# A change to a kernel

A Trainium2 kernel in raw Bass. Each change is traced through the code before it is run; then its result is given, and at the end why.

## The inputs

From the reference program:

~~~python
kernel_name = 'mk_gnn_ffn_d1_gnn_r8_0b0455'
~~~

The reference program's inputs, by name, type and shape:

~~~text
x: float32 [1250, 768]
src: int32 [20000]
dst: int32 [20000]
L0_gnn_W_fc: float32 [64, 64]
L0_gnn_attn_l: float32 [12, 64]
L0_gnn_attn_r: float32 [12, 64]
L0_gnn_W_res: float32 [64, 64]
L0_ffn_gate_w: float32 [32, 768]
L0_ffn_W1: float32 [32, 768, 256]
L0_ffn_b1: float32 [32, 256]
L0_ffn_W2: float32 [32, 256, 256]
L0_ffn_b2: float32 [32, 256]
L0_ffn_W3: float32 [32, 256, 256]
L0_ffn_b3: float32 [32, 256]
L0_ffn_Wl: float32 [32, 256, 768]
L0_ffn_bl: float32 [32, 768]
~~~

## The kernel

This version passes the check below. Parts that the changes do not touch are left out, as marked.

~~~python
from contextlib import ExitStack
import concourse.bass as bass
from concourse import mybir
ALU = mybir.AluOpType
ACT = mybir.ActivationFunctionType
AX = mybir.AxisListType
F32 = mybir.dt.float32
BF16 = mybir.dt.bfloat16
F16 = mybir.dt.float16
I32 = mybir.dt.int32
U32 = mybir.dt.uint32
RMAX = bass.bass_isa.ReduceOp.max
P = 128
SLOPE = 0.2
LN_EPS = 1e-5
GSIZE = 2
WIN = 48
CRING = 8
WSTEP = CRING // GSIZE
WRING = 2
SRING = 4
ACAST = 6
BIAS1 = 4
NEG = 4
WSLOTS = 4
MAX_RANGE = 80.0
MAX_COUNT = 256.0
FAR = 8192.0
class Chain:
    def __init__(self, eng, sem):
        self.eng, self.sem, self.n = eng, sem, 0
    def link(self, ins):
        ins.then_inc(self.sem, 1)
        self.n = self.n + 1
        self.eng.wait_ge(self.sem, self.n)
def at_col(a, i):
    return a[:, i:i + 1] if isinstance(i, int) else a[:, bass.ds(i, 1)]
def at_mid(a, i):
    return a[:, i] if isinstance(i, int) else a[:, bass.ds(i, 1)].squeeze(1)
def run(eng, n, body, chain=None, links=0, first=False):
    n0 = chain.n if chain else 0
    if first:
        body(0, False)
    with eng.Fori(int(first), n - 1) as q:
        if chain:
            chain.n = n0 + q * links
        body(q, False)
    if chain:
        chain.n = n0 + (n - 1) * links
    body(n - 1, True)
def gnn_moe_kernel(nc, x, src, dst, W_fc, attn_l, attn_r, W_res, gate_w,
                   W1, b1, W2, b2, W3, b3, Wl, bl, out, h2_dram, y_dram, res_dram):
    N, F = x.shape
    H, D = attn_l.shape
    E = src.shape[0]
    NX, _, HID = W1.shape
    NT = -(-N // P)
    NP = NT * P
    LAST = N - (NT - 1) * P
    C6 = F // P
    HC = HID // P
    ET = E // P
    EREM = E - ET * P
    ETP = 160
    ET1 = ETP - P
    NG = ETP // GSIZE
    CW = NP + WIN
    KW = NT * WIN
    D1 = D + 1
    ITS = [(0, NT // 2), (NT // 2, NT)]
    PART = NT // 2 * P
    MORE = -(-N // WIN)
    OT = 2 * N // P
    assert NT == 10 and F == 768 and H == 12 and D == 64 and NX == 32 and HID == 256
    with ExitStack() as ctx:
        def sb(name, shape, dt=F32):
            return ctx.enter_context(nc.sbuf_tensor(name, shape, dt))
        def sem(name):
            return ctx.enter_context(nc.semaphore(name))
        banks = [ctx.enter_context(nc.psum_tensor(f"bank{i}", [P, 512], F32)) for i in range(6)]
        duo = ctx.enter_context(nc.psum_tensor("duo", [P, 2, 512], F32))
        ft = sb("ft", [P, NT * H * D1])
# ... lines 83 to 85 left out
        agg = sb("agg", [P, NT * H * D1])
# ... lines 87 to 109 left out
        base = c_mem[:, 0:NT * F].rearrange("p (t f) -> p t f", t=NT)
        def bias_bank(t, i):
            return banks[(1 + 2 * (t % 3) + i) % 6][:, 0:F // 2]
        wslot = [w_mem[:, :], cbf_mem[:, 0:16 * HID], xp_mem[:, 0:16 * HID],
                 c_mem[:, NT * F:NT * F + 16 * HID]]
        w1s = [w[:, 0:C6 * HID].rearrange("p (c m) -> p c m", c=C6) for w in wslot]
        w2s = [w[:, 6 * HID:8 * HID].rearrange("p (c m) -> p c m", c=HC) for w in wslot]
        w3s = [w[:, 8 * HID:10 * HID].rearrange("p (c m) -> p c m", c=HC) for w in wslot]
        wls = [w[:, 10 * HID:16 * HID].rearrange("p (c m) -> p c m", c=HC) for w in wslot]
        xg = [ft[:, F * i:F * (i + 1)] for i in range(2)]
        xgT = [ft[:, F * (2 + i):F * (3 + i)].rearrange("p (c n) -> p c n", c=C6) for i in range(2)]
        ys = [ft[:, F * (4 + i):F * (5 + i)] for i in range(2)]
        hid = [[ft[:, F * 6 + HID * (3 * i + k):F * 6 + HID * (3 * i + k + 1)]
                .rearrange("p (c n) -> p c n", c=HC) for i in range(2)] for k in range(3)]
        YR = 4
        ypair = [agg[:, 2 * F * i:2 * F * (i + 1)] for i in range(YR)]
        xres = [[ft[:, F * (4 + 2 * k + i):F * (5 + 2 * k + i)] for i in range(2)] for k in range(2)]
        def carve(mem, at_float, shape, dt=F32, parts=P):
            n = 1
            for d in shape:
                n *= d
            a = mem[0:parts, at_float:at_float + n]
            if dt != F32:
                a = a.bitcast(dt)
            if len(shape) > 1:
                names = "abcd"[:len(shape)]
                a = a.rearrange(f"p ({' '.join(names)}) -> p {' '.join(names)}",
                                **{c: d for c, d in zip(names[:-1], shape)})
            return a
# ... lines 139 to 146 left out
        bdn = carve(agg, o, [2, P])
        bd = carve(agg, o + 2 * P, [2, P])
        at = carve(agg, o + 4 * P, [C6, 2 * H])
        bda = carve(agg, o + 4 * P + C6 * 2 * H, [C6, 2 * H])
        pen2 = carve(xp_mem, CRING * (P + KW) // 2 + 4 * P, [ETP])
        gate_n = carve(w_mem, 0, [F], parts=NX)
        bn = carve(w_mem, F, [3, HID], parts=NX)
        o = 16 * HID
        mk = carve(cbf_mem, o, [NT, 2, NX])
        o += NT * 2 * NX
        lg, ex, rk, gm = [carve(cbf_mem, o + NT * NX * i, [NT, NX]) for i in range(4)]
        sla = carve(xp_mem, 16 * HID, [4, P])
        o = 16 * HID + 4 * P
        msum, macc = [carve(xp_mem, o + NT * NX // 2 * i, [NT * NX // 2])
                      .bitcast(BF16).rearrange("p (t n) -> p t n", t=NT) for i in range(2)]
        slb = carve(ft, 8 * F, [NT, 2, 2, NX])
        rkm = carve(ft, 8 * F + NT * 4 * NX, [NT, NX])
        c_in = cbf_mem[:, 3 * NP:4 * NP].rearrange("p (t n) -> p t n", t=NT)
        c_row, none_row, e_row, p_row = [cbf_mem[:, i * NP:(i + 1) * NP] for i in range(4)]
        p_t = cbf_mem[:, 4 * NP:5 * NP].rearrange("p (t n) -> p t n", t=NT)
        o = 2 * F
        ov_a = carve(agg, 0, [P])
        ov_b = carve(agg, P, [2, OT])
        ov_v = carve(agg, 2 * P, [2, OT])
        ov_f = carve(agg, 3 * P, [OT])
        ov_s, ov_g = [carve(agg, 3 * P + 32 * i, [OT], I32) for i in (1, 2)]
        ov_rank_i, ov_hi_i, ov_lo_i = [carve(agg, 4 * P + 128 + 32 * i, [NT, 2], I32) for i in range(3)]
        ov_hi, ov_lo, ov_ge, ov_base = [carve(agg, 4 * P + 224 + 32 * i, [NT, 2]) for i in range(4)]
        ov_n, ov_first, ov_end = [carve(agg, 7 * P + 32 * i, [NX]) for i in range(3)]
        ov_ni = carve(agg, 7 * P + 96, [NX], I32)
        ov_tab = carve(agg, 8 * P, [OT, NX])
        ov_tab2 = carve(agg, 8 * P + OT * NX, [OT, NX])
        ov_ex = carve(agg, 8 * P + 2 * OT * NX, [OT])
        ov_exi = carve(agg, 8 * P + 2 * OT * NX + 32, [OT], I32)
        ov_m = carve(agg, 8 * P + 2 * OT * NX + 64, [NT, NX])
        iota_o = carve(agg, 8 * P + 2 * OT * NX + 64 + NT * NX, [OT])
        ident = sb("ident", [P, P])
        ones_f = sb("ones_f", [P, P])
        ones_b = sb("ones_b", [P, P], BF16)
        before = sb("before", [P, P], BF16)
# ... lines 187 to 232 left out
        ex1 = sb("ex1", [P, NT])
        pr = sb("pr", [P, 2, NT])
        psum_pr = sb("psum_pr", [P, NT])
        wk = sb("wk", [P, NT, 2])
        rank = sb("rank", [P, NT, 2])
        slot_v = sb("slot_v", [P, 2, NX])
        slot_f = sb("slot_f", [P, NX])
        slot_s = sb("slot_s", [P, NX], I32)
        slot_g = sb("slot_g", [P, NX], I32)
        gi = [sb(f"gi{i}", [P, 1], I32) for i in range(2)]
        so = [sb(f"so{i}", [P, 1], I32) for i in range(2)]
        (const_ready, pool_chain, dve_chain, edges_zeroed, edges_in, gnnw_zeroed, gnnw_in, small_in,
         edges_float, edges_turned, lo_ready, lo_spread, key_ready, oha_ready, ohb_ready, window_done,
         window_added, counts_ready, bd_turned, bd_ready, bda_done, bda_ready, var1_ready, sd1_ready, var2_ready, sd2_ready, h_ready, h_turned, hT_ready,
         ft_done, ft_ready, res_copied, red_ready, allr_ready, fa_ready, e_made, e_ready, a2_turned, a2T_ready,
         small_turned, smallT_ready, a2m_ready, a2_spread, a2b_ready, compared, mask_ready, x_made, hi_ready,
         rest_made, mid_ready, xp_ready, sums_done, t2_ready, sums_added, x1_ready, h2_ready, h2_turned,
         h2T_ready, logits_done, logits_read, ex_in, ex_lg, ex_made, ex_ready, m_ready, rank_done, gm_ready, gm_turned,
         gmT_ready, sl_ready, slots_done, slots_ready, bias_done, base_ready, xg_zeroed, xg_turned, xgT_a,
         xgT_d, l1_done, g1_ready, l2_done, g2_ready, l3_done, z_ready, l4a_done, l4_done, ya_ready,
         yd_ready, gathers_begun, scatters_begun, neg_ready, ft_free, rden_ready, scaled, maxed, maxed_index, counts_added, counts_zeroed, const2_ready, far_ready, far_all_ready, flag1_ready, more_step, flag2_ready, wide_step, attention_done, rank_max_ready, rank_all_ready, flag3_ready, extra_step, ex_in_w, ex_in_x, ex_out,
         sum_ready, out_done) = [sem(n) for n in (
             "const_ready pool_chain dve_chain edges_zeroed edges_in gnnw_zeroed gnnw_in small_in "
             "edges_float edges_turned lo_ready lo_spread key_ready oha_ready ohb_ready window_done "
# ... lines 257 to 260 left out
             "h2T_ready logits_done logits_read ex_in ex_lg ex_made ex_ready m_ready rank_done gm_ready gm_turned "
             "gmT_ready sl_ready slots_done slots_ready bias_done base_ready xg_zeroed xg_turned xgT_a "
             "xgT_d l1_done g1_ready l2_done g2_ready l3_done z_ready l4a_done l4_done ya_ready "
             "yd_ready gathers_begun scatters_begun neg_ready ft_free rden_ready scaled maxed maxed_index counts_added counts_zeroed const2_ready far_ready far_all_ready flag1_ready more_step flag2_ready wide_step attention_done rank_max_ready rank_all_ready flag3_ready extra_step ex_in_w ex_in_x ex_out "
             "sum_ready out_done").split()]
        x_in = [sem(f"x_in{i}") for i in range(2)]
        res_out = [sem(f"res_out{i}") for i in range(2)]
        xr_in = [sem(f"xr_in{i}") for i in range(2)]
        h2_out = [sem(f"h2_out{i}") for i in range(2)]
        w_in = [sem(f"w_in{i}") for i in range(WSLOTS)]
        xg_in = [sem(f"xg_in{i}") for i in range(2)]
        y_out = [sem(f"y_out{i}") for i in range(2)]
        ypair_in = [sem(f"ypair_in{i}") for i in range(YR)]
        MK = 8 + 5 * NG
        WH = 17
        W0, WT = 4, 6 + WH * H
        XS = 58
        X0, XK = XS + 4 * 2 * NT + 5, 20
        block = ctx.enter_context(nc.Block())
        def rows(t):
            return LAST if t == NT - 1 else P
        def chunks(a, c):
            n = a.shape[-1] // P
            return a.rearrange("p (q c) -> p c q", c=n)[:, c, :]
        @block.sync
        def _(sp):
# ... lines 287 to 309 left out
            for t in range(2, NT + 3):
# ... lines 311 to 313 left out
                if t >= 3:
                    u = t - 3
                    sp.wait_ge(res_copied, 3 * (u + 1))
                    sp.dma_start(res_dram[u * P:(u + 1) * P, :], rt[u % 2]).then_inc(res_out[u % 2], 16)
            def load_expert(e, s):
                for tile, w in ((w1s, W1), (w2s, W2), (w3s, W3), (wls, Wl)):
                    w_e = w[e] if isinstance(e, int) else w[bass.ds(e, 1), :, :].squeeze(0)
                    sp.dma_start(tile[s].rearrange("p c m -> p (c m)"),
                                 w_e.rearrange("(p c) m -> p (c m)", p=P)).then_inc(w_in[s], 16)
            sp.wait_ge(smallT_ready, 2)
            load_expert(0, 0)
            for i in range(2):
                sp.wait_ge(res_out[i], 16 * (NT // 2))
            sp.wait_ge(ft_free, 1)
            for t in range(NT + 1):
                if t == 2:
                    sp.wait_ge(attention_done, 1)
                if t >= 2:
                    sp.wait_ge(x1_ready, t - 1)
                if t < NT:
                    sp.dma_start(xres[0][t % 2][0:rows(t), :], x[t * P:t * P + rows(t), :])\
                        .then_inc(xr_in[t % 2], 16)
                    sp.dma_start(xres[1][t % 2], res_dram[t * P:(t + 1) * P, :]).then_inc(xr_in[t % 2], 16)
                if t in (3, 5, 7):
                    load_expert(t // 2, t // 2)
                if t >= 2:
                    sp.wait_ge(h2_ready, t - 1)
                    sp.dma_start(h2_dram[(t - 2) * P:(t - 1) * P, :], xg[t % 2]).then_inc(h2_out[t % 2], 16)
            sp.wait_ge(h2_ready, NT)
            sp.dma_start(h2_dram[(NT - 1) * P:NT * P, :], xg[1]).then_inc(h2_out[1], 16)
            with sp.Fori(1, NX // WSLOTS) as q:
                for s in range(WSLOTS):
                    sp.wait_ge(l4_done, q * WSLOTS + (s + 1 - WSLOTS))
                    load_expert(q * WSLOTS + s, s)
            sp.wait_ge(flag3_ready, 1)
            with sp.If(sp.value_load(flags[0:1, 2:3]) > 0):
                with sp.Fori(0, OT) as j:
                    sp.wait_ge(extra_step, j * XK + (X0 + 1))
                    e = sp.snap(sp.value_load(at_col(ov_exi[0:1, :], j)), min_val=0, max_val=NX - 1)
                    for tile, w in ((w1s, W1), (w2s, W2), (w3s, W3), (wls, Wl)):
# ... lines 354 to 357 left out
            for i in range(2):
                sp.wait_ge(y_out[i], 16 * (NX // 2))
            for t in range(NT + YR - 1):
                if t < NT:
                    if t >= YR:
                        sp.wait_ge(sum_ready, t - YR + 1)
                    sp.dma_start(ypair[t % YR][0:rows(t), :],
                                 y_dram[2 * t * P:2 * (t * P + rows(t)), :]
                                 .rearrange("(p k) f -> p (k f)", k=2)).then_inc(ypair_in[t % YR], 16)
                u = t - (YR - 1)
                if u >= 0:
# ... lines 369 to 372 left out
        def _(pool):
# ... lines 374 to 409 left out
            def parts(h, s):
                pool.wait_ge(xp_ready, h + 1)
                for b in range(2):
                    g.tensor_tensor(x12[:, :, b, :], at_mid(ft4.rearrange("p t h e -> p h t e"), h),
                                    at_mid(e12[:, b].rearrange("p t h -> p h t"), h).unsqueeze(2)
                                    .broadcast_to([P, NT, D1]), ALU.mult).then_inc(x_made, 1)
                pool.wait_ge(hi_ready, h + 1)
                g.tensor_tensor(x12, x12, xp[s][:, :, 0], ALU.subtract).then_inc(rest_made, 1)
                pool.wait_ge(mid_ready, h + 1)
                g.tensor_tensor(xp[s][:, :, 2], x12, xp[s][:, :, 1], ALU.subtract).then_inc(xp_ready, 1)
# ... lines 420 to 429 left out
            pool.sem_inc(ft_free, 1)
            pool.wait_ge(rden_ready, 1)
            with pool.Fori(0, NT) as t:
                g.tensor_tensor(at_mid(base, t).rearrange("p (h e) -> p h e", h=H), at_mid(agg4, t)[:, :, 0:D],
                                at_mid(rden, t).unsqueeze(2).broadcast_to([P, H, D]), ALU.mult)\
                    .then_inc(scaled, 1)
            for i in range(2):
                pool.wait_ge(h2_out[i], 16 * (NT // 2))
            pool.wait_ge(h2_turned, 2 + NT)
            for i in range(2):
                g.memset(xg[i], 0.0).then_inc(xg_zeroed, 1)
            pool.wait_ge(xg_zeroed, 2)
            pool.wait_ge(slots_ready, 1)
            token_bound = pool.to_reg(NP - 1)
            row_bound = pool.to_reg(2 * NP - 1)
            def gather(e, b):
                ch.link(g.tensor_copy(gi[b][:, :], at_col(slot_g, e)))
                pool.sem_inc(gathers_begun, 1)
                g.indirect_dma_start(xg[b], None, h2_dram, bass.IndirectOffsetOnAxis(gi[b][:, 0:1], 0),
                                     bounds_check=token_bound, oob_is_err=False).then_inc(xg_in[b], 16)
            def scatter(e, b):
                ch.link(g.tensor_copy(so[b][:, :], at_col(slot_s, e)))
                pool.wait_ge(ya_ready, e + 1)
                pool.wait_ge(yd_ready, e + 1)
                pool.sem_inc(scatters_begun, 1)
                g.indirect_dma_start(y_dram, bass.IndirectOffsetOnAxis(so[b][:, 0:1], 0), ys[b], None,
                                     bounds_check=row_bound, oob_is_err=False).then_inc(y_out[b], 16)
            gather(0, 0)
            gather(1, 1)
            def pair(q, last):
                for b in range(2):
                    e = q * 2 + b
                    if not last:
                        pool.wait_ge(xg_turned, e + 1)
                        gather(e + 2, b)
                    pool.wait_ge(y_out[b], q * 16)
                    scatter(e, b)
            pool.wait_ge(rank_max_ready, 1)
            g.partition_all_reduce(rank_all[:, :], rank_max[:, :], P, RMAX).then_inc(rank_all_ready, 1)
            run(pool, NX // 2, pair, ch, 4, first=True)
            pool.wait_ge(flag3_ready, 1)
            with pool.If(pool.value_load(flags[0:1, 2:3]) > 0):
                g.iota(iota_o, pattern=[[1, OT]], base=0, channel_multiplier=0,
                       allow_small_or_imprecise_dtypes=True).then_inc(extra_step, 1)
                pool.wait_ge(y_out[0], NX // 2 * 16)
                with pool.Fori(0, OT) as j:
                    pool.wait_ge(extra_step, j * XK + (X0 + 1))
                    g.tensor_copy(gi[0][:, :], at_col(ov_g, j)).then_inc(extra_step, 1)
                    pool.wait_ge(extra_step, j * XK + (X0 + 2))
                    g.tensor_copy(so[0][:, :], at_col(ov_s, j)).then_inc(extra_step, 1)
                    pool.wait_ge(extra_step, j * XK + (X0 + 3))
                    pool.sem_inc(gathers_begun, 1)
                    g.indirect_dma_start(xg[0], None, h2_dram, bass.IndirectOffsetOnAxis(gi[0][:, 0:1], 0),
                                         bounds_check=token_bound, oob_is_err=False).then_inc(ex_in_x, 16)
                    pool.wait_ge(extra_step, j * XK + (X0 + XK - 1))
# ... lines 485 to 490 left out
        def _(dve):
# ... lines 492 to 530 left out
            def one_hot_rows(q, part):
                n = CRING // 2
                r0 = part * n
                dve.wait_ge(window_done, q * WSTEP + (part + 1) * (WSTEP // 2))
                v.tensor_tensor(oha[:, r0:r0 + n, :], iota_p[:, :].unsqueeze(1).broadcast_to([P, n, P]),
                                (jp_h[:, q * CRING + r0:q * CRING + r0 + n] if isinstance(q, int) else
                                 jp_h[:, bass.ds(q * CRING + r0, n)]).unsqueeze(2).broadcast_to([P, n, P]),
                                ALU.is_equal).then_inc(oha_ready, n)
            def one_hot_columns(q, part, i):
                r = part * CRING // 2 + i
                v.tensor_scalar(ohb[:, r, :], iota_k[:, :], at_col(key, q * CRING + r), None,
                                ALU.is_equal).then_inc(ohb_ready, 1)
            def add_window(q, part, i):
                w = part * WSTEP // 2 + i
                gq = q * WSTEP + w
                lo = dve.value_load(at_col(lo_int[0:1, :], gq), min_val=0, max_val=N - 1)
                dve.wait_ge(window_done, gq + (WSTEP + 1))
                dve.wait_ge(window_added, gq + WRING)
                v.tensor_tensor(c32[:, :, bass.ds(lo, WIN)], c32[:, :, bass.ds(lo, WIN)],
                                banks[w % WRING][:, 0:KW].rearrange("p (t n) -> p t n", t=NT), ALU.add)\
                    .then_inc(window_added, 1)
            def windows(q, last):
                for part in range(2):
                    q1, p1 = (q, 1) if part == 0 else (q + 1, 0)
# ... lines 555 to 565 left out
            def norm(t, xin, hout, var_ready, sd_ready, done, meanwhile=None):
                for i in range(2):
                    link(v.bn_stats(bns[:, i, :], xin[:, i * F // 2:(i + 1) * F // 2]))
                dve.wait_ge(done, t)
                link(v.bn_aggr(mv[:, :], bns[:, :, :]))
                v.tensor_scalar(ve[:, :], mv[:, 1:2], LN_EPS, None, ALU.add).then_inc(var_ready, 1)
                if meanwhile:
                    meanwhile()
                dve.wait_ge(sd_ready, t + 1)
                link(v.reciprocal(rstd[:, :], sd[:, :]))
                v.tensor_scalar(hout, xin, mv[:, 0:1], rstd[:, 0:1], ALU.subtract, ALU.mult).then_inc(done, 1)
            def norm1(t, s, q):
                dve.wait_ge(x_in[s], q * 16 + 16)
                dve.wait_ge(h_turned, t + 1)
                norm(t, xt[s], ht[s], var1_ready, sd1_ready, h_ready)
            def copy_sums(t):
                s = t % 2
                if t >= 2:
                    dve.wait_ge(res_out[s], t // 2 * 16)
                dve.wait_ge(ft_done, t * 2 + 2)
                v.tensor_copy(rt[s][:, 0:512], banks[4][:, :]).then_inc(res_copied, 1)
                v.tensor_copy(rt[s][:, 512:F], banks[5][:, 0:F - 512]).then_inc(res_copied, 1)
                v.tensor_copy(a12[:, t], banks[5][:, 256:256 + 2 * H]).then_inc(res_copied, 1)
# ... lines 589 to 593 left out
            QT = ETP // CRING // NT
# ... lines 595 to 687 left out
            def add_sum(h, s, t):
                r = (s * NT + t) % SRING
                dve.wait_ge(t2_ready, h * NT + (t + 1))
                v.scalar_tensor_tensor(at_mid(agg4[:, t], h), banks[r][:, 0:D1], at_col(f12[:, 0, t, :], h),
                                       t2[:, r, :], ALU.mult, ALU.subtract).then_inc(sums_added, 1)
            def heads(hh, last):
                for s in range(2):
                    h = hh * 2 + s
                    masks(h, 1, lambda t: add_sum(h, s, t))
                    if last and s == 1:
                        for t in range(NT // 2, NT):
                            add_sum(h, s, t)
                    else:
                        masks(h + 1, 0, lambda t: add_sum(h, s, NT // 2 + t))
# ... lines 702 to 753 left out
            def x1_norm(t, s, q):
                bt = at_mid(base, t)
                dve.wait_ge(xr_in[s], q * 32 + 32)
                dve.wait_ge(scaled, t + 1)
                link(v.tensor_tensor(bt, bt, xres[1][s], ALU.add))
                v.scalar_tensor_tensor(bt, bt, 0.0, xres[0][s], ALU.max, ALU.add).then_inc(x1_ready, 1)
                dve.wait_ge(x1_ready, t + 1)
                dve.wait_ge(h2_turned, t + 1)
                dve.wait_ge(h2_out[s], q * 16)
                norm(t, bt, xg[s], var2_ready, sd2_ready, h2_ready,
                     (lambda: largest(t - 2)) if t >= 2 else None)
            def largest(t):
                dve.wait_ge(logits_read, t + 1)
                v.max(mx8[:, t, :], lg[:, t, :]).then_inc(maxed, 1)
                dve.wait_ge(maxed, t + 1)
                v.max_index(ix8[:, t, :], mx8[:, t, :], lg[:, t, :]).then_inc(maxed_index, 1)
# ... lines 770 to 794 left out
            for k in range(2):
# ... lines 796 to 799 left out
                link(v.tensor_tensor(slb[:, :, k, 1, :], mk[:, :, k, :],
                                     wk[:, :, k:k + 1].broadcast_to([P, NT, NX]), ALU.mult))
            v.tensor_tensor(gm[:, :, :], slb[:, :, 0, 1, :], slb[:, :, 1, 1, :], ALU.add).then_inc(gm_ready, 1)
            dve.wait_ge(rank_done, 2)
            link(v.tensor_copy(n_all[:, :], banks[4][:, 0:NX]))
# ... lines 805 to 824 left out
            def add_biases(ts):
                for t in ts:
                    dve.wait_ge(bias_done, t + 1)
                    for i in range(2):
                        v.tensor_tensor(base[:, t, i * F // 2:(i + 1) * F // 2],
                                        base[:, t, i * F // 2:(i + 1) * F // 2], bias_bank(t, i), ALU.add)\
                            .then_inc(base_ready, 1)
            add_biases(range(BIAS1))
            def turn(e, b):
                dve.wait_ge(xg_turned, e + 1)
                v.tensor_copy(xgT[b][:, 3:6, :], duo[:, 1, 0:3 * P].rearrange("p (c n) -> p c n", c=3))\
                    .then_inc(xgT_d, 1)
            def group(q, last):
                for s in range(WSLOTS):
                    e, b = q * WSLOTS + s, s % 2
                    if not (last and s == WSLOTS - 1):
                        turn(e + 1, 1 - b)
                    for m in range(HC):
                        dve.wait_ge(l3_done, e * 2 + (m + 1))
                        v.tensor_scalar(hid[2][b][:, m, :], banks[2 + m][:, 0:P], at_col(bT[:, 2, m, :], e),
                                        None, ALU.add).then_inc(z_ready, 1)
                    dve.wait_ge(l4_done, e + 1)
                    dve.wait_ge(y_out[b], q * 32 + 16 * (s // 2))
                    v.tensor_scalar(ys[b][:, F // 2:F], banks[5][:, 0:F // 2], at_col(slot_v[:, 1, :], e),
                                    None, ALU.mult).then_inc(yd_ready, 1)
# ... lines 850 to 853 left out
                def then(ins):
                    ins.then_inc(extra_step, 1)
                    step[0] += 1
                    dve.wait_ge(extra_step, step[0])
# ... lines 858 to 924 left out
            for t in range(NT):
                dve.wait_ge(ypair_in[t % YR], 16 * (t // YR + 1))
                for k in range(2):
                    ins = v.tensor_tensor(base[0:rows(t), t, :], base[0:rows(t), t, :],
# ... lines 929 to 934 left out
        def _(act):
            a = nc.scalar
            def deviation(t, var_ready, sd_ready):
                act.wait_ge(var_ready, t + 1)
                a.activation(sd[:, :], ve[:, :], ACT.Sqrt).then_inc(sd_ready, 1)
            deviation(0, var1_ready, sd1_ready)
            def tiles1(q, last):
                for s in range(2):
                    t = q * 2 + s
# ... lines 944 to 974 left out
            def pick(h):
                act.wait_ge(a2_spread, h)
                a.activation(a2m[:, :], a2T[:, :], ACT.Copy, scale=at_col(ident[0:H, :], h)).then_inc(a2m_ready, 1)
            def spread0(h):
                act.wait_ge(a2_spread, h + 1)
                act.wait_ge(compared, h * (2 * NT) + NT)
                a.activation(a2b[:, 0:512], banks[4][:, :], ACT.Copy).then_inc(a2b_ready, 1)
                a.activation(a2b[:, 512:PART], duo[:, 0, 0:PART - 512], ACT.Copy).then_inc(a2b_ready, 1)
            def spread1(h):
                act.wait_ge(compared, h * (2 * NT) + 2 * NT)
                a.activation(a2b[:, PART:1024], duo[:, 0, PART - 512:512], ACT.Copy).then_inc(a2b_ready, 1)
                a.activation(a2b[:, 1024:NP], duo[:, 1, 0:NP - 1024], ACT.Copy).then_inc(a2b_ready, 1)
            def high(h, s):
                act.wait_ge(x_made, h * 2 + 2)
                act.wait_ge(sums_done, h * NT)
                a.activation(xp[s][:, :, 0], x12, ACT.Copy).then_inc(hi_ready, 1)
            def middle(h, s):
                act.wait_ge(rest_made, h + 1)
                a.activation(xp[s][:, :, 1], x12, ACT.Copy).then_inc(mid_ready, 1)
            def second_sums(h, s, ts):
                for t in ts:
                    r = (s * NT + t) % SRING
                    act.wait_ge(sums_done, h * NT + (t + 1 + NT))
                    a.activation(t2[:, r, :], banks[r][:, D1:2 * D1], ACT.Copy,
                                 scale=at_col(f12[:, 1, t, :], h)).then_inc(t2_ready, 1)
            def heads(hh, last):
                for s in range(2):
                    h = hh * 2 + s
# ... lines 1003 to 1035 left out
            deviation(0, var2_ready, sd2_ready)
            def tiles2(q, last):
                for s in range(2):
                    t = q * 2 + s
                    if not (last and s == 1):
                        deviation(t + 1, var2_ready, sd2_ready)
                    act.wait_ge(h2_turned, t + 3)
                    for i in range(2):
                        a.activation(xgT[s][:, 3 * i:3 * i + 3, :],
                                     duo[:, i, 0:3 * P].rearrange("p (c n) -> p c n", c=3), ACT.Copy)\
                            .then_inc(h2T_ready, 1)
                    act.wait_ge(logits_done, t + 1)
                    a.activation(at_mid(lg, t), banks[4 + s][:, 0:NX], ACT.Copy).then_inc(logits_read, 1)
# ... lines 1049 to 1056 left out
            for i in range(3):
                n = min(512, NP - 512 * i)
                a.activation(gmT[:, 512 * i:512 * i + n], banks[1 + i][0:NX, 0:n], ACT.Copy).then_inc(gmT_ready, 1)
            def turn(e, b):
                act.wait_ge(xg_turned, e + 1)
                a.activation(xgT[b][:, 0:3, :], duo[:, 0, 0:3 * P].rearrange("p (c n) -> p c n", c=3), ACT.Copy)\
                    .then_inc(xgT_a, 1)
            def gelu1(e, b):
                for m in range(HC):
                    act.wait_ge(l1_done, e * 2 + (m + 1))
                    a.activation(hid[0][b][:, m, :], banks[m][:, 0:P], ACT.Gelu,
                                 bias=at_col(bT[:, 0, m, :], e)).then_inc(g1_ready, 1)
            def group(q, last):
                for s in range(WSLOTS):
                    e, b = q * WSLOTS + s, s % 2
                    more = not (last and s == WSLOTS - 1)
                    if more:
                        turn(e + 1, 1 - b)
                    for m in range(HC):
                        act.wait_ge(l2_done, e * 2 + (m + 1))
                        a.activation(hid[1][b][:, m, :], banks[2 + m][:, 0:P], ACT.Gelu,
                                     bias=at_col(bT[:, 1, m, :], e)).then_inc(g2_ready, 1)
                    if more:
                        gelu1(e + 1, 1 - b)
                    act.wait_ge(l4a_done, e + 1)
                    act.wait_ge(y_out[b], q * 32 + 16 * (s // 2))
                    a.activation(ys[b][:, 0:F // 2], banks[4][:, 0:F // 2], ACT.Copy,
                                 scale=at_col(slot_v[:, 1, :], e)).then_inc(ya_ready, 1)
# ... lines 1085 to 1099 left out
        def _(pe):
            T = nc.tensor
# ... lines 1102 to 1113 left out
            pe.wait_ge(lo_ready, 1)
            T.matmul(banks[2][:, 0:NG], ones_f[0:1, :], lo_min[0:1, :], start=True, stop=True).then_inc(lo_spread, 1)
            for k in range(2):
                ins = T.transpose(banks[3][:, k * P:(k + 1) * P], bdn[:, k, :], ident[:, :])
            ins.then_inc(bd_turned, 1)
            T.matmul(banks[4][:, 0:C6 * 2 * H], bdn[:, 0, :], at[:, :, :].rearrange("p c n -> p (c n)"),
                     start=True, stop=True).then_inc(bda_done, 1)
            pe.wait_ge(key_ready, 1)
            pe.wait_ge(bd_ready, 1)
            def windows(q, part):
                for w in range(part * WSTEP // 2, (part + 1) * WSTEP // 2):
                    pe.wait_ge(window_added, q * WSTEP + (w + 1))
                    for k in range(GSIZE):
                        r = w * GSIZE + k
                        pe.wait_ge(oha_ready, q * CRING + (r + 1))
                        pe.wait_ge(ohb_ready, q * CRING + (r + 1))
                        ins = T.matmul(banks[w % WRING][:, 0:KW], oha[:, r, :], ohb[:, r, :],
                                       start=(k == 0), stop=(k == GSIZE - 1))
                    ins.then_inc(window_done, 1)
            pe.wait_ge(bda_ready, 1)
            def transposes(tile, done):
                for c in range(C6):
                    ins = T.transpose(duo[:, c // 3, P * (c % 3):P * (c % 3) + P],
                                      tile(c), ident[:, :])
                ins.then_inc(done, 1)
            def tiles1(q, last):
                for s in range(2):
                    t = q * 2 + s
# ... lines 1142 to 1188 left out
            def spread(h):
                pe.wait_ge(a2m_ready, h + 1)
                pe.wait_ge(a2b_ready, h * 4)
                T.matmul(banks[4][:, :], ones_f[0:H, :], a2m[:, 0:512], start=True, stop=True)
                T.matmul(duo[:, 0, :], ones_f[0:H, :], a2m[:, 512:1024], start=True, stop=True)
                T.matmul(duo[:, 1, 0:NP - 1024], ones_f[0:H, :], a2m[:, 1024:NP], start=True, stop=True)\
                    .then_inc(a2_spread, 1)
            def heads(hh, last):
                for s in range(2):
                    h = hh * 2 + s
# ... lines 1199 to 1226 left out
            with pe.Else():
# ... lines 1228 to 1231 left out
                with pe.Fori(0, NT) as t:
# ... lines 1233 to 1238 left out
                    with pe.Fori(0, H) as h:
# ... lines 1240 to 1255 left out
                        ins.then_inc(wide_step, 1)
            def tiles2(q, last):
                for s in range(2):
                    t = q * 2 + s
                    pe.wait_ge(h2_ready, t + 1)
                    pe.wait_ge(h2T_ready, t * 2)
                    transposes(lambda c: chunks(xg[s], c), h2_turned)
                    pe.wait_ge(h2T_ready, t * 2 + 2)
                    pe.wait_ge(logits_read, q * 2)
                    for c in range(C6):
                        ins = T.matmul(banks[4 + s][:, 0:NX], xgT[s][:, c, :], gateT[:, c, :],
                                       start=(c == 0), stop=(c == C6 - 1))
                    ins.then_inc(logits_done, 1)
# ... lines 1269 to 1272 left out
            T.matmul(banks[0][:, 0:NT * NX], ones_b[:, :], macc[:, :, :].rearrange("p t n -> p (t n)"),
                     start=False, stop=True).then_inc(rank_done, 1)
            for k, chosen in enumerate((macc, msum)):
                ins = T.matmul(banks[4][:, 0:NX], ones_b[:, :], chosen[:, NT - 1, :], start=(k == 0), stop=(k == 1))
# ... lines 1277 to 1281 left out
            for n in range(2 * NT):
                pe.wait_ge(sl_ready, n + 1)
                T.matmul(banks[0][:, 0:2 * NX], sla[:, n % 4, :],
                         slb[:, n // 2, n % 2].rearrange("p k n -> p (k n)"),
                         start=(n == 0), stop=(n == 2 * NT - 1)).then_inc(slots_done, 1)
            pe.wait_ge(gmT_ready, 3)
            pe.wait_ge(slots_ready, 1)
            def biases(ts):
                for t in ts:
                    if t >= 3:
                        pe.wait_ge(base_ready, 2 * (t - 2))
                    for i in range(2):
                        ins = T.matmul(bias_bank(t, i), gmT[:, t * P:(t + 1) * P],
                                       bln[:, i * F // 2:(i + 1) * F // 2], start=True, stop=True)
                    ins.then_inc(bias_done, 1)
            biases(range(BIAS1))
            pe.wait_ge(base_ready, 2 * BIAS1)
            def turn(e, b, q, half):
                pe.wait_ge(xg_in[b], q * 32 + 16 * (half + 1))
                pe.wait_ge(xgT_a, e)
                pe.wait_ge(xgT_d, e)
                transposes(lambda c: chunks(xg[b], c), xg_turned)
            def layer1(e, s, b, m, q):
                if m == 0:
                    pe.wait_ge(w_in[s], q * 64 + 64)
                    pe.wait_ge(xgT_a, e + 1)
                    pe.wait_ge(xgT_d, e + 1)
                pe.wait_ge(g1_ready, e * 2 + (m - 1) if not isinstance(e, int) or e > 0 else 0)
                for c in range(C6):
                    ins = T.matmul(banks[m][:, 0:P], chunks(w1s[s][:, c, :], m), xgT[b][:, c, :],
                                   start=(c == 0), stop=(c == C6 - 1))
                ins.then_inc(l1_done, 1)
            def layer(w, xin, done):
                for m in range(HC):
                    for c in range(HC):
                        ins = T.matmul(banks[2 + m][:, 0:P], chunks(w[:, c, :], m), xin[:, c, :],
                                       start=(c == 0), stop=(c == HC - 1))
                    ins.then_inc(done, 1)
            def group(q, last):
                for s in range(WSLOTS):
                    e, b = q * WSLOTS + s, s % 2
                    more = not (last and s == WSLOTS - 1)
                    q1, s1 = (q, s + 1) if s < WSLOTS - 1 else (q + 1, 0)
                    if more:
                        turn(e + 1, 1 - b, q1, s1 // 2)
                    pe.wait_ge(g1_ready, e * 2 + 2)
                    pe.wait_ge(z_ready, e * 2)
                    layer(w2s[s], hid[0][b], l2_done)
                    if more:
                        layer1(e + 1, s1, 1 - b, 0, q1)
                    pe.wait_ge(g2_ready, e * 2 + 2)
                    layer(w3s[s], hid[1][b], l3_done)
                    if more:
                        layer1(e + 1, s1, 1 - b, 1, q1)
                    pe.wait_ge(z_ready, e * 2 + 2)
                    pe.wait_ge(ya_ready, e)
                    pe.wait_ge(yd_ready, e)
                    for i, done in enumerate((l4a_done, l4_done)):
                        for c in range(HC):
                            ins = T.matmul(banks[4 + i][:, 0:F // 2], hid[2][b][:, c, :],
                                           wls[s][:, c, i * F // 2:(i + 1) * F // 2],
                                           start=(c == 0), stop=(c == HC - 1))
                        ins.then_inc(done, 1)
            turn(0, 0, 0, 0)
            for m in range(HC):
                layer1(0, 0, 0, m, 0)
            run(pe, NX // WSLOTS, group, first=True)
            pe.wait_ge(flag3_ready, 1)
            with pe.If(pe.value_load(flags[0:1, 2:3]) > 0):
                for i in range(2 * NT):
                    pe.wait_ge(extra_step, XS + 4 * i + 3)
                    T.matmul(banks[0][:, 0:2 * OT], ov_a, ov_b.rearrange("p k n -> p (k n)"),
                             start=(i == 0), stop=(i == 2 * NT - 1)).then_inc(extra_step, 1)
                with pe.Fori(0, OT) as j:
                    n = j * XK + (X0 + 1)
                    pe.wait_ge(extra_step, n + 2)
                    pe.wait_ge(ex_in_x, j * 16 + 16)
                    transposes(lambda c: chunks(xg[0], c), extra_step)
                    pe.wait_ge(extra_step, n + 5)
                    pe.wait_ge(ex_in_w, j * 64 + 64)
# ... lines 1362 to 1385 left out
_INS = ['x', 'src', 'dst', 'L0_gnn_W_fc', 'L0_gnn_attn_l', 'L0_gnn_attn_r', 'L0_gnn_W_res', 'L0_ffn_gate_w',
        'L0_ffn_W1', 'L0_ffn_b1', 'L0_ffn_W2', 'L0_ffn_b2', 'L0_ffn_W3', 'L0_ffn_b3', 'L0_ffn_Wl', 'L0_ffn_bl']
_DEBUG = False
def kernel(**inputs):
# ... lines 1390 to 1395 left out
    for name in _INS:
        a = _np.ascontiguousarray(inputs[name])
        arrays[f"in_{name}"] = a
        args.append(nc.dram_tensor(f"in_{name}", a.shape, _mybir.dt.from_np(a.dtype), kind="ExternalInput").ap())
    n, f = inputs['x'].shape
    padded = -(-n // 128) * 128
    out = nc.dram_tensor("out", (n, f), _mybir.dt.float32, kind="ExternalOutput").ap()
    kind = "ExternalOutput" if _DEBUG else "Internal"
    h2 = nc.dram_tensor("h2", (padded, f), _mybir.dt.float32, kind=kind).ap()
    y = nc.dram_tensor("y", (2 * padded, f), _mybir.dt.float32, kind=kind).ap()
    res = nc.dram_tensor("res", (padded, f), _mybir.dt.float32, kind=kind).ap()
# ... lines 1407 to 1410 left out
~~~

## The check

Each version is built for the chip and then run in the instruction-level simulator with its race detector on. The run must end, and the outputs must be finite and agree with the reference within bounds. A version can fail by a data race, a semaphore race, a deadlock, NaN or inf, wrong values, a read of memory that it has not written, or a refusal by the build. The simulator fills memory that was never written with NaN and refuses most reads of bytes that still belong to an earlier tile.

## Change 1, to the kernel above

~~~diff
--- before.py
+++ after.py
@@ -20,7 +20,7 @@
 WRING = 2
 SRING = 4
 ACAST = 6
-BIAS1 = 4
+BIAS1 = 6
 NEG = 4
 WSLOTS = 4
 MAX_RANGE = 80.0
@@ -116,7 +116,7 @@
         w2s = [w[:, 6 * HID:8 * HID].rearrange("p (c m) -> p c m", c=HC) for w in wslot]
         w3s = [w[:, 8 * HID:10 * HID].rearrange("p (c m) -> p c m", c=HC) for w in wslot]
         wls = [w[:, 10 * HID:16 * HID].rearrange("p (c m) -> p c m", c=HC) for w in wslot]
-        xg = [ft[:, F * i:F * (i + 1)] for i in range(2)]
+        xg = [ft[:, F * i:F * (i + 1)] for i in (0, 1, 8, 9)]
         xgT = [ft[:, F * (2 + i):F * (3 + i)].rearrange("p (c n) -> p c n", c=C6) for i in range(2)]
         ys = [ft[:, F * (4 + i):F * (5 + i)] for i in range(2)]
         hid = [[ft[:, F * 6 + HID * (3 * i + k):F * 6 + HID * (3 * i + k + 1)]
@@ -239,7 +239,7 @@
         slot_f = sb("slot_f", [P, NX])
         slot_s = sb("slot_s", [P, NX], I32)
         slot_g = sb("slot_g", [P, NX], I32)
-        gi = [sb(f"gi{i}", [P, 1], I32) for i in range(2)]
+        gi = [sb(f"gi{i}", [P, 1], I32) for i in range(WSLOTS)]
         so = [sb(f"so{i}", [P, 1], I32) for i in range(2)]
         (const_ready, pool_chain, dve_chain, edges_zeroed, edges_in, gnnw_zeroed, gnnw_in, small_in,
          edges_float, edges_turned, lo_ready, lo_spread, key_ready, oha_ready, ohb_ready, window_done,
@@ -268,7 +268,7 @@
         xr_in = [sem(f"xr_in{i}") for i in range(2)]
         h2_out = [sem(f"h2_out{i}") for i in range(2)]
         w_in = [sem(f"w_in{i}") for i in range(WSLOTS)]
-        xg_in = [sem(f"xg_in{i}") for i in range(2)]
+        xg_in = [sem(f"xg_in{i}") for i in range(WSLOTS)]
         y_out = [sem(f"y_out{i}") for i in range(2)]
         ypair_in = [sem(f"ypair_in{i}") for i in range(YR)]
         MK = 8 + 5 * NG
@@ -334,13 +334,13 @@
                     sp.dma_start(xres[0][t % 2][0:rows(t), :], x[t * P:t * P + rows(t), :])\
                         .then_inc(xr_in[t % 2], 16)
                     sp.dma_start(xres[1][t % 2], res_dram[t * P:(t + 1) * P, :]).then_inc(xr_in[t % 2], 16)
-                if t in (3, 5, 7):
-                    load_expert(t // 2, t // 2)
                 if t >= 2:
                     sp.wait_ge(h2_ready, t - 1)
                     sp.dma_start(h2_dram[(t - 2) * P:(t - 1) * P, :], xg[t % 2]).then_inc(h2_out[t % 2], 16)
             sp.wait_ge(h2_ready, NT)
             sp.dma_start(h2_dram[(NT - 1) * P:NT * P, :], xg[1]).then_inc(h2_out[1], 16)
+            for s in range(1, WSLOTS):
+                load_expert(s, s)
             with sp.Fori(1, NX // WSLOTS) as q:
                 for s in range(WSLOTS):
                     sp.wait_ge(l4_done, q * WSLOTS + (s + 1 - WSLOTS))
@@ -436,9 +436,9 @@
             for i in range(2):
                 pool.wait_ge(h2_out[i], 16 * (NT // 2))
             pool.wait_ge(h2_turned, 2 + NT)
-            for i in range(2):
+            for i in range(WSLOTS):
                 g.memset(xg[i], 0.0).then_inc(xg_zeroed, 1)
-            pool.wait_ge(xg_zeroed, 2)
+            pool.wait_ge(xg_zeroed, WSLOTS)
             pool.wait_ge(slots_ready, 1)
             token_bound = pool.to_reg(NP - 1)
             row_bound = pool.to_reg(2 * NP - 1)
@@ -454,19 +454,19 @@
                 pool.sem_inc(scatters_begun, 1)
                 g.indirect_dma_start(y_dram, bass.IndirectOffsetOnAxis(so[b][:, 0:1], 0), ys[b], None,
                                      bounds_check=row_bound, oob_is_err=False).then_inc(y_out[b], 16)
-            gather(0, 0)
-            gather(1, 1)
-            def pair(q, last):
-                for b in range(2):
-                    e = q * 2 + b
+            for s in range(WSLOTS):
+                gather(s, s)
+            def group(q, last):
+                for s in range(WSLOTS):
+                    e = q * WSLOTS + s
                     if not last:
                         pool.wait_ge(xg_turned, e + 1)
-                        gather(e + 2, b)
-                    pool.wait_ge(y_out[b], q * 16)
-                    scatter(e, b)
+                        gather(e + WSLOTS, s)
+                    pool.wait_ge(y_out[s % 2], q * 32 + 16 * (s // 2))
+                    scatter(e, s % 2)
             pool.wait_ge(rank_max_ready, 1)
             g.partition_all_reduce(rank_all[:, :], rank_max[:, :], P, RMAX).then_inc(rank_all_ready, 1)
-            run(pool, NX // 2, pair, ch, 4, first=True)
+            run(pool, NX // WSLOTS, group, ch, 2 * WSLOTS, first=True)
             pool.wait_ge(flag3_ready, 1)
             with pool.If(pool.value_load(flags[0:1, 2:3]) > 0):
                 g.iota(iota_o, pattern=[[1, OT]], base=0, channel_multiplier=0,
@@ -1296,11 +1296,11 @@
                     ins.then_inc(bias_done, 1)
             biases(range(BIAS1))
             pe.wait_ge(base_ready, 2 * BIAS1)
-            def turn(e, b, q, half):
-                pe.wait_ge(xg_in[b], q * 32 + 16 * (half + 1))
+            def turn(e, q, s):
+                pe.wait_ge(xg_in[s], q * 16 + 16)
                 pe.wait_ge(xgT_a, e)
                 pe.wait_ge(xgT_d, e)
-                transposes(lambda c: chunks(xg[b], c), xg_turned)
+                transposes(lambda c: chunks(xg[s], c), xg_turned)
             def layer1(e, s, b, m, q):
                 if m == 0:
                     pe.wait_ge(w_in[s], q * 64 + 64)
@@ -1323,7 +1323,7 @@
                     more = not (last and s == WSLOTS - 1)
                     q1, s1 = (q, s + 1) if s < WSLOTS - 1 else (q + 1, 0)
                     if more:
-                        turn(e + 1, 1 - b, q1, s1 // 2)
+                        turn(e + 1, q1, s1)
                     pe.wait_ge(g1_ready, e * 2 + 2)
                     pe.wait_ge(z_ready, e * 2)
                     layer(w2s[s], hid[0][b], l2_done)
@@ -1342,7 +1342,7 @@
                                            wls[s][:, c, i * F // 2:(i + 1) * F // 2],
                                            start=(c == 0), stop=(c == HC - 1))
                         ins.then_inc(done, 1)
-            turn(0, 0, 0, 0)
+            turn(0, 0, 0)
             for m in range(HC):
                 layer1(0, 0, 0, m, 0)
             run(pe, NX // WSLOTS, group, first=True)
~~~

### Trace

1. The diff, in order.
- `BIAS1` 4 to 6: the split of the bias tiles; `bias_bank`, `bias_done`, `base_ready`.
- `xg` from two buffers to four, at ft blocks 0, 1, 8, 9.
- `gi` and `xg_in` from two to four.
- SP: `load_expert` for experts 1 to 3 moves from t = 3, 5, 7 to after the last h2 store.
- Pool: four memsets of `xg`, wait `xg_zeroed` for 4.
- Pool: four gathers ahead, `pair` becomes `group` of four, `run` with 8 groups and 8 links.
- PE: `turn(e, q, s)` waits `xg_in[s]` and reads `xg[s]`; its two callers change.

2. BIAS1. `bias_bank` gives banks 1,2 for t%3 = 0, banks 3,4 for 1, banks 5,0 for 2. PE for t=3 waits `base_ready` 2, when tile 0's two adds are done; t=4 waits 4, t=5 waits 6. Each releases exactly the pair reused. DVE runs `add_biases(range(BIAS1))`, making 12 increments, and PE's `pe.wait_ge(base_ready, 2 * BIAS1)` asks for 12. All six banks are drained before layer 1 writes banks 0 and 1. The remaining tiles are in lines left out; t=6 would wait 8, which is already reached, and its placement against banks in use is not visible.

3. Weight loads. Slots 1 to 3 lie in cbf_mem[0:4096], xp_mem[0:4096] and c_mem from 7680. The printed routing data in cbf_mem starts at `16 * HID` = 4096, and `sla` in xp_mem at 4096. Starting the loads later takes them further from earlier readers. Counts per `w_in[s]` remain 64 per expert, and `layer1` waits `q * 64 + 64`. The Fori from q=1 waits `l4_done` of q*4+s-3, which is 1 for expert 4, so slot 0 is free. Order on the SP queue keeps each slot's first load issued ahead of its second, and the second additionally follows `l4_done` of the first's reader. That closes.

4. Extent of `xg`. ft has 10*12*65 = 7800 floats. Block 8 is 6144:6912, block 9 is 6912:7680; both are in bounds. `xres` covers blocks 4 to 7 (3072:6144). `hid` covers 4608 to 4608+6*256 = 6144. `ys` is 3072:4608, and `xgT` 1536:3072. None touches blocks 8 and 9.

5. Who else holds blocks 8 and 9? `slb = carve(ft, 8 * F, [NT, 2, 2, NX])` has 10*2*2*32 = 1280 floats: 6144:7424. `rkm = carve(ft, 8 * F + NT * 4 * NX, [NT, NX])` has 320: 7424:7744. So `xg[2]` lies wholly inside `slb`, and `xg[3]` covers the tail of `slb` (6912:7424) and 256 floats of `rkm`. Is their use over before the Pool writes?

6. The Pool's order is: wait `h2_out[i]` 80 each, wait `h2_turned` 12, then `g.memset(xg[i], 0.0)` for i = 0 to 3, then `xg_zeroed` 4, and only then `pool.wait_ge(slots_ready, 1)`. The waits before the memsets show that h2 has been stored and that PE has transposed its last tile. Neither says anything about routing.

7. Users of `slb`. DVE writes `slb[:, :, k, 1, :]` from `mk` and `wk` for k = 0, 1, then reads both for `gm`. PE reads `slb[:, n // 2, n % 2]` as the moving operand of 20 matmuls, each gated by `sl_ready`, each incrementing `slots_done`. `slots_ready` likely follows from those sums; PE waits it after them and before the biases. These come after the logits of the last tile, as the top-8 and the weights depend on `lg`. The last logits matmul itself follows the last h2 transpose. So the Pool's release comes before, or at the same time as, the routing phase, not after it.

8. Does any path order the memsets of xg[2] and xg[3] against those accesses? From DVE or PE to Pool the only routing edge is `slots_ready`, waited after the memsets. From Pool to DVE the edge would be `xg_zeroed`, whose only printed wait is the Pool's own. Parts of the DVE's routing code (770 to 794, 796 to 799, 805 to 824) are left out. They could only add waits on the DVE's side. PE's slot loop waits `sl_ready` from the routing side. In the printed lines the write and the accesses are unordered. The Trainium skill's overview says engines run independently and synchronize only by semaphores, and that unsynchronized access to the same memory is a real hazard.

9. For the two old buffers the early memset is closed: blocks 0 and 1 are read by the h2 stores and PE transposes, exactly what `h2_out` and `h2_turned` cover. The new buffers inherited that guard, but their previous holders are `slb` and `rkm`. The values are also exposed: zeros landing after the DVE's writes erase one-hot ranks or weights, so slots would come out wrong. The race detector meets the unordered pair earlier than the final comparison.

10. Gathers. They stand after `slots_ready`, so the gather's write of block 8 follows all `slots_done` reads. Expert e+4 into `xg[s]` waits `xg_turned` e+1, after PE has read expert e. `turn` for expert q*4+s waits `xg_in[s]` q*16+16: 16 for expert 2, 32 for expert 6, 128 for expert 31. `gi[s]` is rewritten only after the gather that read it completed, through `xg_in[s]` and `xg_turned`.

11. Scatters. Buffer b = s%2 has had q*2 + s//2 scatters before expert e; the wait `q * 32 + 16 * (s // 2)` equals that in increments. For q=3, s=2 it asks 112, and seven earlier scatters give 112. Chain links are 4 gathers and 4 scatters = 8 per group, matching `2 * WSLOTS`; the last group has only 4, with exact n in the body. No circular wait: scatter(e) needs `ya_ready` e+1, while PE's turn of e+1 needs a gather issued earlier. No printed line waits on `gathers_begun`.

12. Weighing. The expert pipeline counts close. The fault is the memset of blocks 8 and 9 under live `slb` (and `rkm`) with `slots_ready` waited too late. Wrong values are possible after it, but the unordered access is met on any schedule by a detector. The forecast is a data race in SBUF between the Pool memset and the DVE or PE accesses of `slb`.

Verdict before the run: it fails with a data race (chance of passing: 4 in 100).

### Result

The version failed with a data race.

~~~text
RaceCondition: Single-core race (core 0)
WRITE(ft) without proper synchronization with prior op WRITE(ft) which is Pool instruction #87, but this WRITE is only synchronized with Pool instructions through #84.
Prior Instruction I-510 :  PL Memset out=[dt.float32@ft_set+6144:[[7800, 128], [1, 768]]] mode=Const constant=0  update:S[xg_zeroed]++1
Current Instruction I-3830 : DVE TensorTensor wait:S[dve_chain]>=133 out=[dt.float32@ft_set+6144:[[7800, 128], [128, 10], [1, 32]]] in=[dt.float32@cbf_mem_set+4096:[[6400, 128], [64, 10], [1, 32]], dt.float32@pair_id_set:[[20, 128], [2, 10], [0, 32]]] op=AluOpType.mult  update:S[dve_chain]++1
~~~

## Trying a fix

Steps 5 to 8 found it: Pool #87, I-510, is the third memset, `xg[2]` at ft+6144; I-3830 is the DVE's product into `slb`, and it is ordered only through Pool #84. `slots_ready` must precede the memsets, which also protects `rkm` under `xg[3]`.

~~~diff
--- before.py
+++ after.py
@@ -437,8 +437,8 @@
                 pool.wait_ge(h2_out[i], 16 * (NT // 2))
             pool.wait_ge(h2_turned, 2 + NT)
+            pool.wait_ge(slots_ready, 1)
             for i in range(WSLOTS):
                 g.memset(xg[i], 0.0).then_inc(xg_zeroed, 1)
             pool.wait_ge(xg_zeroed, WSLOTS)
-            pool.wait_ge(slots_ready, 1)
             token_bound = pool.to_reg(NP - 1)
             row_bound = pool.to_reg(2 * NP - 1)
~~~

With `slots_ready` waited first, all four memsets should follow the routing's writes and the 20 slot matmuls that read `slb`; `xg_zeroed` still orders them before the gathers. No printed routing line waits on `xg_zeroed`, so no circle appears. The left-out lines carry the risk: the increment of `slots_ready`, a later use of `rkm`, or the remaining bias tiles after the larger `BIAS1`. The counts for gathers and scatters close, so a pass is likely. Chance of passing: 84 in 100.

The patched version passed the check.

The run passed; the patched version was not run on a chip. The patch cures the fault: the memsets now follow the routing. It gives up the overlap of all four with it, though `xg[0]` and `xg[1]` did not need that. The try's "`slots_ready` must precede the memsets" is too strong: holding back only those of `xg[2]` and `xg[3]`, or carving `slb` and `rkm` elsewhere, would also serve. That `slots_ready` follows the last use of `rkm` rests on left-out lines.

## Why change 1 failed

The deciding rule is in the message: a write must be ordered after a prior write to the same bytes. Before the change, ft blocks 8 and 9 belonged to no `xg`, so the early memsets touched only blocks 0 and 1, whose users `h2_out` and `h2_turned` cover. A chip would be exposed too: engines synchronize only by semaphores, so a late memset could erase routing data (not run).

The trace in hindsight. The forecast was right, and for the real cause. Steps 5 to 8 decided it: the overlap 6144:6912 with `slb`, and `slots_ready` waited only after the memsets.

Step 8 is false in "the only routing edge is `slots_ready`": Pool also has `pool.wait_ge(rank_max_ready, 1)`, though it stands after the memsets and the first four gathers and orders nothing here. The 128 of step 10 and the 112 of step 11 hold.

Step 8 rested partly on left-out DVE lines; the message settles that they held no wait that ordered the reported write after this memset. Step 7 named the `wk` products, while the reported write is the `pair_id` product in left-out lines. The overlap of `rkm` with `xg[3]` is likely the same fault, but no message names it; the patched version holds that memset back as well. The placement of bias tile 6 rested on left-out lines, and the patched version passed with `BIAS1` at 6.

To carry over. When a ring of buffers grows into a shared allocation, list every other carve over the new bytes, and check that the waits before the first write, even a zeroing memset, cover those users and not just the users of the old slots. A user that comes after the ring's accesses must wait for them instead.
